# A change to a kernel

A Trainium2 kernel in raw Bass. Each change is traced through the code before it is run; then its result is given, and at the end why.

## The inputs

The reference program's inputs, by name, type and shape:

~~~text
x: float32 [16, 112, 256]
ctx_1024: float32 [16, 375, 256]
mask_Bx1xSxS2_ff1: float32 [16, 1, 112, 375]
g_xattn: float32 [2]
g_ffn: float32 [2]
L0_xattn_Wq: float32 [256, 1024]
L0_xattn_Wk: float32 [256, 1024]
L0_xattn_Wv: float32 [256, 1024]
L0_xattn_Wo: float32 [1024, 256]
L0_xattn_bo: float32 [256]
L0_ffn_w_gate: float32 [768, 256]
L0_ffn_w_up: float32 [768, 256]
L0_ffn_w_down: float32 [256, 768]
L1_xattn_wq_w: float32 [256, 256]
L1_xattn_wq_b: float32 [256]
L1_xattn_wk_w: float32 [256, 256]
L1_xattn_wk_b: float32 [256]
L1_xattn_wv_w: float32 [256, 256]
L1_xattn_wv_b: float32 [256]
L1_xattn_wo_w: float32 [256, 256]
L1_xattn_wo_b: float32 [256]
L1_ffn_norm_weight: float32 [256]
L1_ffn_router_w: float32 [8, 256]
L1_ffn_sw1: float32 [256, 1024]
L1_ffn_sb1: float32 [1024]
L1_ffn_sw2: float32 [1024, 256]
L1_ffn_sb2: float32 [256]
L1_ffn_ew1: float32 [8, 256, 1024]
L1_ffn_eb1: float32 [8, 1024]
L1_ffn_ew2: float32 [8, 1024, 256]
L1_ffn_eb2: float32 [8, 256]
~~~

## The kernel

This version passes the check below. Parts that the changes do not touch are left out, as marked.

~~~python
import concourse.bass as bass
from concourse import mybir
from contextlib import ExitStack
F32 = mybir.dt.float32
# ... lines 5 to 10 stand in the diff
B, S, D, NC = 16, 112, 256, 375
T = B * S
KD = D // 128
NKV, KV = 3, 125
H = 16
DH0, DH1 = 64, 16
IN0 = H * DH0
CK0 = IN0 // 128
FF0 = 768
OC0 = FF0 // 128
FF1 = 1024
HC1 = FF1 // 128
E = 8
MAXT = (2 * T + E * 127) // 128
ROW = D + 1 + E
PACK = 7
NPACK = (MAXT + PACK - 1) // PACK
W1N, W2N = KD * FF1, HC1 * D
WN = W1N + W2N
CH, LB = 1024, 3
QBLK = 32
TG = 4
NG = B // TG
GW = TG * S
NP = H // 2
WS = 32.0
# ... lines 37 to 42 stand in the diff
class Chain:
    def __init__(self, eng, sem):
        self.eng, self.sem, self.n = eng, sem, 0
    def __call__(self, instruction):
        self.n += 1
        instruction.then_inc(self.sem, 1)
        self.eng.wait_ge(self.sem, self.n)
def make_allocators(nc, ctx):
    def sb(name, shape, dt=F32):
        return ctx.enter_context(nc.sbuf_tensor(name, shape, dt))
    def ps(name, shape, dt=F32):
        return ctx.enter_context(nc.psum_tensor(name, shape, dt))
    def sem(name):
        return ctx.enter_context(nc.semaphore(name))
    return sb, ps, sem
def clear_semaphores(nc):
    used = sorted(nc.released_uncleared_semaphores)
    with nc.Block() as block:
        @block.gpsimd
        def _(pool):
            nc.gpsimd.sem_clear(range(used[0], used[-1] + 1))
def setup_phase(nc, A, x_res, ident32, ident16, gates, x_in, g_in):
    with ExitStack() as ctx:
        sb, ps, sem = make_allocators(nc, ctx)
        zeroed, made = sem("id_zeroed"), sem("id_made")
        block = ctx.enter_context(nc.Block())
        @block.sync
        def _(sp):
            sp.dma_start(x_res[:], A["x"].rearrange("(t p) d -> p t d", p=S)).then_inc(x_in, 16)
            for i, name in enumerate(("g_xattn", "g_ffn")):
# ... lines 73 to 81 left out
def norm_phase(nc, tag, x_res, ident32, xh, xl, n_out=None, rms_w=None, quant=None, weights=((), 0), start=None,
               quantiser=None):
    with ExitStack() as ctx:
        sb, ps, sem = make_allocators(nc, ctx)
# ... lines 86 to 93 left out
        amax, inv = sb(f"{tag}_amax", [128, 2]), sb(f"{tag}_inv", [128, 1])
        tp = ps(f"{tag}_tp", [128, 4, 512])
        loads, stage_cols = weights
        SB = 3
        stage = sb(f"{tag}_stage", [128, SB, stage_cols]) if loads else None
        arrived = [sem(f"{tag}_w_in{i}") for i in range(SB)]
        scaled, w_hi, w_lo, rms_in, tanh_done = (sem(f"{tag}_{n}") for n in (
            "scaled", "w_hi", "w_lo", "rms_in", "tanh_done"))
        chain, var_ready, std_ready = sem(f"{tag}_chain"), sem(f"{tag}_var_ready"), sem(f"{tag}_std_ready")
        xn_ready, transposed, hi_done, lo_done = (sem(f"{tag}_{n}") for n in
                                                  ("xn_ready", "transposed", "hi_done", "lo_done"))
        amax_part, amax_all = sem(f"{tag}_amax_part"), sem(f"{tag}_amax_all")
        norms = 1 if rms_w is None else 2
        if quantiser is not None:
            quantiser.allocate(sb, ps, sem)
        block = ctx.enter_context(nc.Block())
        @block.sync
        def _(sp):
# ... lines 112 to 115 left out
            for i, (src, hi, lo) in enumerate(loads):
                wait(sp, w_lo, i - (SB - 1))
                sp.dma_start(stage[:, i % SB, 0:hi.free_size()].rearrange("p (a b) -> p a b", a=src.shape[1]),
                             src).then_inc(arrived[i % SB], 16)
        @block.vector
        def _(dve):
            link = Chain(dve, chain)
            def statistics(src, epsilon, ms):
                for t in range(B):
                    last = nc.vector.bn_stats(stats[:, t, :], src[:, t, :])
# ... lines 126 to 147 left out
            statistics(x_res, 1e-5, False)
            for t in range(B):
                last = nc.vector.tensor_scalar(xn[:, t, :], x_res[:, t, :], mv[:, t, 0:1], rstd[:, t:t + 1],
                                               ALU.subtract, ALU.mult)
# ... lines 152 to 160 left out
            if quant is not None:
                link(last)
                nc.vector.tensor_reduce(amax[0:S, 0:1], xn[:], AX.XY, ALU.max,
                                        apply_absolute_value=True).then_inc(amax_part, 1)
# ... lines 165 to 169 left out
                nc.vector.tensor_scalar(xn[:], xn[:], -MAGIC, None, ALU.add).then_inc(xn_ready, B)
            for j in range(NG * KD):
                g, k = j // KD, j % KD
                dve.wait_ge(hi_done, j + 1)
                nc.vector.tensor_tensor(xl[:, k, g * GW:(g + 1) * GW], tp[:, j % 4, 0:GW],
                                        xh[:, k, g * GW:(g + 1) * GW], ALU.subtract).then_inc(lo_done, 1)
# ... lines 176 to 178 left out
        def _(pool):
            for i, (src, hi, lo) in enumerate(loads):
                pool.wait_ge(w_hi, i + 1)
                nc.gpsimd.tensor_tensor(lo, stage[:, i % SB, 0:hi.free_size()], hi, ALU.subtract).then_inc(w_lo, 1)
            if quant is not None:
                quantiser.divide(pool)
                pool.wait_ge(amax_part, 1)
                nc.gpsimd.partition_all_reduce(amax[:, 1:2], amax[:, 0:1], 128,
                                               bass.bass_isa.ReduceOp.max).then_inc(amax_all, 1)
                quantiser.multiply(pool)
        @block.scalar
        def _(act):
            def split(i):
                src, hi, lo = loads[i]
                st = stage[:, i % SB, 0:hi.free_size()]
                act.wait_ge(arrived[i % SB], 16 * (i // SB + 1))
                nc.scalar.activation(st, st, ACT.Copy, scale=WS).then_inc(scaled, 1)
                act.wait_ge(scaled, i + 1)
                nc.scalar.activation(hi, st, ACT.Copy).then_inc(w_hi, 1)
# ... lines 198 to 207 left out
            if start is not None:
                _, g_in, gates, tanh_g = start
                act.wait_ge(g_in, 32)
                nc.scalar.activation(tanh_g[:], gates[:], ACT.Tanh).then_inc(tanh_done, 1)
            for j in range(NG * KD):
                g, k = j // KD, j % KD
                act.wait_ge(transposed, j + 1)
                nc.scalar.activation(xh[:, k, g * GW:(g + 1) * GW], tp[:, j % 4, 0:GW],
                                     ACT.Copy).then_inc(hi_done, 1)
# ... lines 217 to 219 left out
        def _(pe):
            for j in range(NG * KD):
                g, k = j // KD, j % KD
                pe.wait_ge(xn_ready, TG * (g + 1))
# ... lines 224 to 233 left out
def products(nc, out, pairs):
    n = len(pairs)
    for i, (wh, wl, mh, ml) in enumerate(pairs):
        nc.tensor.matmul(out, wh, mh, start=(i == 0), stop=False)
        nc.tensor.matmul(out, wh, ml, start=False, stop=False)
        last = nc.tensor.matmul(out, wl, mh, start=False, stop=(i == n - 1))
    return last
def attention0_phase(nc, A, x_res, xh, xl, ident32, tanh_g, ctx16, start):
    SC = float(DH0) ** -0.5 / (WS * WS)
    PW = 384
    with ExitStack() as ctx:
        sb, ps, sem = make_allocators(nc, ctx)
# ... lines 246 to 256 left out
        gate = sb("a0_gate", [S, 1])
# ... lines 258 to 276 left out
        (ctx_in, bo_in, zeroed, ctx_hi, ctx_lo, scored, max_ready, exp_done,
         p_transposed, pt_hi, pt_lo, pv_done, job_done, job_hi, job_lo,
         o_ready, chain, bo_scaled, bo_added, ctx_kept) = (sem(f"a0_{n}") for n in names)
# ... lines 280 to 287 left out
        G = B * NP
# ... lines 289 to 314 left out
        def _(pe):
            def project(name, b, bank):
# ... lines 317 to 342 left out
                last.then_inc(job_done, 1)
            def job(name, b):
                i = NUMBER[name, b]
                wait(pe, job_lo, i - 1)
                if name == "K0":
                    pe.wait_ge(ctx_lo, b + 1)
                if name == "OT0":
                    pe.wait_ge(o_ready, 2 * b + 1)
                if name == "OT1":
                    pe.wait_ge(o_ready, 2 * b + 2)
                if name == "W":
                    pe.wait_ge(job_lo, NUMBER["OT1", b] + 1)
                project(name, b, i % 2)
            def scores(g):
# ... lines 357 to 360 left out
                for n, (q, k) in enumerate(((qh, kh), (qh, kl), (ql, kh))):
                    for i in range(2):
                        r = slice(64 * i, 64 * i + 64)
                        mm = nc.tensor.matmul(ps_s[:, i, 0:NC], q[r, c, p, :], k[r, c, p, :],
                                              start=(n == 0), stop=(n == 2))
                        if n == 2:
                            mm.then_inc(scored, 1)
            def transposes(g):
                for i in range(2):
                    pe.wait_ge(exp_done, 2 * g + i + 1)
                    wait(pe, pt_lo, 2 * (g - 1) + i + 1)
                    for t in range(NKV):
                        mm = nc.tensor.transpose(ps_t[:, i, t * S:(t + 1) * S],
                                                 p32[:, g % 2, i, t * KV:t * KV + 128], ident32[0:S, 0:S])
                    mm.then_inc(p_transposed, 1)
# ... lines 376 to 407 left out
        def _(act):
            def high(name, b):
                i = NUMBER[name, b]
                bank, c = i % 2, b % 2
                act.wait_ge(job_done, i + 1)
# ... lines 413 to 425 left out
            def exponentials(g):
                for i in range(2):
                    act.wait_ge(max_ready, 2 * g + i + 1)
                    h = 2 * (g % NP) + i
                    nc.scalar.activation(p32[:, g % 2, i, 0:NC], ps_s[0:S, i, 0:NC], ACT.Exp,
                                         bias=nb[:, g % 2, i:i + 1], scale=SC,
                                         accum_out=rsum[:, h:h + 1]).then_inc(exp_done, 1)
            def transposed_high(g):
                for i in range(2):
                    act.wait_ge(p_transposed, 2 * g + i + 1)
                    wait(act, pv_done, 2 * (g - 2) + i + 1)
                    nc.scalar.activation(pt[:, g % 2, i, 0, :, 0:S], ps_t[0:KV, i, 0:NKV * S].rearrange(
                        "p (t s) -> p t s", t=NKV), ACT.Copy).then_inc(pt_hi, 1)
            act.wait_ge(ctx_in, 16)
            nc.scalar.activation(cx[:, 0, 0, :, :], ctx32[:], ACT.Copy).then_inc(ctx_hi, 1)
# ... lines 441 to 443 left out
            for g in range(SLOTS):
                js = [j for j in slot_jobs(g) if j[0] != "W"]
                if 0 <= g - 1 < G:
# ... lines 447 to 449 left out
                if g < G:
# ... lines 451 to 454 left out
        def _(pool):
# ... lines 456 to 458 left out
            for b in range(B):
                nc.gpsimd.tensor_tensor(x_res[:, b, :], x_res[:, b, :], bo_g[:], ALU.add).then_inc(bo_added, 1)
            for b in range(1, B):
                c = b % 2
                pool.wait_ge(ctx_in, 16 * b + 16)
                if b >= 2:
                    pool.wait_ge(job_done, NUMBER["V12", b - 2] + 1)
                    pool.wait_ge(job_done, NUMBER["K7", b - 2] + 1)
# ... lines 467 to 469 left out
                nc.gpsimd.tensor_tensor(cx[:, c, 1, :, :], ctx32[:], cx[:, c, 0, :, :], ALU.subtract).then_inc(ctx_lo, 1)
        @block.vector
        def _(dve):
            link = Chain(dve, chain)
            def low(name, b):
                i = NUMBER[name, b]
                bank, c = i % 2, b % 2
                if name == "W":
                    dve.wait_ge(job_done, i + 1)
                    nc.vector.scalar_tensor_tensor(out=x_res[:, b, :], in0=ps_j[0:S, bank, 0:D], scalar=gate[:],
                                                   in1=x_res[:, b, :], op0=ALU.mult, op1=ALU.add).then_inc(job_lo, 1)
                    return
                dve.wait_ge(job_hi, HI_NUMBER[name, b] + 1)
                if name[0] == "V":
                    h, t = int(name[1]), int(name[2])
                    hc = slice(h * 512, (h + 1) * 512)
                    last = nc.vector.tensor_tensor(vl[:, t, hc], ps_j[0:KV, bank, :], vh[:, t, hc], ALU.subtract)
                elif name[0] == "K":
                    p = int(name[1])
                    last = nc.vector.tensor_tensor(kl[:, c, p, :], ps_j[:, bank, 0:NC], kh[:, c, p, :], ALU.subtract)
                elif name[0] == "Q":
                    p = 4 * int(name[1])
                    last = nc.vector.tensor_tensor(
                        ql[:, c, p:p + 4, 0:S], ps_j[:, bank, 0:4 * S].rearrange("p (h s) -> p h s", h=4),
                        qh[:, c, p:p + 4, 0:S], ALU.subtract)
                else:
                    k = 4 * int(name[2])
                    last = nc.vector.tensor_tensor(flat(otl[:, k:k + 4, :]), ps_j[:, bank, 0:4 * S],
                                                   flat(oth[:, k:k + 4, :]), ALU.subtract)
# ... lines 499 to 505 left out
            def transposed_low(g):
                for i in range(2):
                    dve.wait_ge(pt_hi, 2 * g + i + 1)
                    nc.vector.tensor_tensor(pt[:, g % 2, i, 1, :, 0:S], ps_t[0:KV, i, 0:NKV * S].rearrange(
                        "p (t s) -> p t s", t=NKV), pt[:, g % 2, i, 0, :, 0:S], ALU.subtract).then_inc(pt_lo, 1)
            def normalise(g):
                b, half = g // NP, (g % NP) // 4
                hh = slice(8 * half, 8 * half + 8)
# ... lines 514 to 519 left out
                    rinv[:, hh].unsqueeze(2).to_broadcast([S, 8, DH0]), ALU.mult).then_inc(o_ready, 1)
            dve.wait_ge(ctx_hi, 1)
            nc.vector.tensor_tensor(cx[:, 0, 1, :, :], ctx32[:], cx[:, 0, 0, :, :], ALU.subtract).then_inc(ctx_lo, 1)
            dve.wait_ge(bo_in, 16)
            nc.vector.tensor_scalar(bo_g[:], bo[:], tanh_g[0:S, 0:1], None, ALU.mult).then_inc(bo_scaled, 1)
            link(nc.vector.tensor_scalar(gate[:], tanh_g[0:S, 0:1], 1.0 / (WS * WS), None, ALU.mult))
            dve.wait_ge(zeroed, 4)
            for name, b in FIRST:
                low(name, b)
            dve.wait_ge(bo_added, B)
            for g in range(SLOTS):
                js = slot_jobs(g)
                if g < G:
                    maxima(g)
                for name, b in js[:1]:
                    low(name, b)
                if 0 <= g - 1 < G:
                    transposed_low(g - 1)
                if 0 <= g - 2 < G and (g - 2) % 4 == 3:
                    normalise(g - 2)
                for name, b in js[1:]:
                    low(name, b)
def feed_forward0_phase(nc, A, x_res, xh, xl, ident32, tanh_g):
    with ExitStack() as ctx:
        sb, ps, sem = make_allocators(nc, ctx)
        wup, wgt = (sb(f"f0_{n}", [128, 2, KD, FF0], F16) for n in ("wup", "wgt"))
        wdn = sb("f0_wdn", [128, 2, OC0, D], F16)
        sx = sb("f0_sx", [128, 1])
# ... lines 548 to 715 stand in the diff
        self.nc, self.A, self.out, self.ident32 = nc, A, (wup, wgt, wdn), ident32
    def allocate(self, sb, ps, sem):
        NU, ND = OC0 * D, KD * FF0
        self.cols = (slice(0, NU), slice(NU, 2 * NU), slice(2 * NU, 2 * NU + ND))
        self.w, self.q = sb("qw_w", [128, 2 * NU + ND]), sb("qw_q", [128, 2 * NU + ND])
        self.bmax, self.bscale, self.binv = (sb(f"qw_{n}", [128, (2 * NU + ND) // QBLK])
                                             for n in ("bmax", "bscale", "binv"))
        self.magic = sb("qw_magic", [128, 1])
        self.tp = ps("qw_tp", [128, 4, 512])
        self.w_in = [sem(f"qw_w_in{m}") for m in range(3)]
        (self.chain, self.scales, self.divided, self.rounded, self.whole, self.ready, self.transposed, self.hi_done,
         self.lo_done) = (sem(f"qw_{n}") for n in ("chain", "scales", "divided", "rounded", "whole", "ready",
                                                   "transposed", "hi_done", "lo_done"))
        self.groups = []
        for m in range(2):
            for k in range(KD):
                for o0 in range(0, OC0, 3):
                    self.groups.append((m, k, o0 * 128, [m * NU + o * D + k * 128 for o in range(o0, o0 + 3)]))
        for k in range(OC0):
            self.groups.append((2, k, 0, [2 * NU + o * FF0 + k * 128 for o in range(KD)]))
    def blocks(self, a, m):
        return a[:, self.cols[m]].rearrange("p (n b) -> p n b", b=QBLK)
    def per_block(self, a, m):
        c = self.cols[m]
        return a[:, c.start // QBLK:c.stop // QBLK]
    def spread(self, a, m):
        one = self.per_block(a, m)
        return one.unsqueeze(2).to_broadcast([128, one.shape[1], QBLK])
    def load(self, sp):
        for m, name in enumerate(self.NAMES):
# ... lines 746 to 748 left out
    def block_scales(self, dve):
        link = Chain(dve, self.chain)
        link(self.nc.vector.memset(self.magic[:], MAGIC))
        for m in range(3):
            dve.wait_ge(self.w_in[m], 16)
            bmax, bscale, binv = (self.per_block(a, m) for a in (self.bmax, self.bscale, self.binv))
            link(self.nc.vector.tensor_reduce(bmax, self.blocks(self.w, m), AX.X, ALU.max,
                                              apply_absolute_value=True))
# ... lines 757 to 763 left out
    def add_magic(self, act, m):
        act.wait_ge(self.divided, m + 1)
        c = self.cols[m]
        self.nc.scalar.activation(self.q[:, c], self.q[:, c], ACT.Identity, bias=self.magic[:]
                                  ).then_inc(self.rounded, 1)
    def integers(self, dve):
        for m in range(3):
            dve.wait_ge(self.rounded, m + 1)
            c = self.cols[m]
            self.nc.vector.tensor_scalar(self.q[:, c], self.q[:, c], -MAGIC, 7.0, ALU.add, ALU.min
# ... lines 774 to 779 left out
    def transpose(self, pe):
        for n, (m, k, c0, srcs) in enumerate(self.groups):
            pe.wait_ge(self.ready, m + 1)
            wait(pe, self.lo_done, n - 3)
            for i, s in enumerate(srcs):
                mm = self.nc.tensor.transpose(self.tp[:, n % 4, i * 128:(i + 1) * 128], self.q[:, s:s + 128],
                                              self.ident32[:])
            mm.then_inc(self.transposed, 1)
    def high(self, act):
        for n, (m, k, c0, srcs) in enumerate(self.groups):
            w = 128 * len(srcs)
            act.wait_ge(self.transposed, n + 1)
            self.nc.scalar.activation(self.out[m][:, 0, k, c0:c0 + w], self.tp[:, n % 4, 0:w], ACT.Copy, scale=WS
                                      ).then_inc(self.hi_done, 1)
    def low(self, dve):
        for n, (m, k, c0, srcs) in enumerate(self.groups):
            w = 128 * len(srcs)
            dve.wait_ge(self.hi_done, n + 1)
            self.nc.vector.scalar_tensor_tensor(out=self.out[m][:, 1, k, c0:c0 + w], in0=self.tp[:, n % 4, 0:w],
                                                scalar=WS, in1=self.out[m][:, 0, k, c0:c0 + w], op0=ALU.mult,
                                                op1=ALU.subtract).then_inc(self.lo_done, 1)
def attention1_phase(nc, A, x_res, xh, xl, ident32, ident16, tanh_g, ctx16, xg, out, kept, cleared):
    SC = float(DH1) ** -0.5 / (WS * WS)
# ... lines 803 to 805 left out
    VW = DH1 + 1
    PW = 384
    with ExitStack() as ctx:
        sb, ps, sem = make_allocators(nc, ctx)
        wq, wk, wv, wo = (sb(f"a1_{n}", [128, 2, KD, D], F16) for n in ("wq", "wk", "wv", "wo"))
        norm_phase(nc, "n2", x_res, ident32, xh, xl, weights=([
# ... lines 812 to 815 left out
        bias = sb("a1_bias", [128, 3, KD])
        bias_q = sb("a1_bias_q", [128, 2, KD])
        bo, bo_g = sb("a1_bo", [S, D]), sb("a1_bo_g", [S, D])
        gate = sb("a1_gate", [S, 1])
        own = sb("a1_own", [128, 2])
        neg16 = sb("a1_neg16", [128, 128], F16)
        cx = sb("a1_cx", [128, 2, 2, KD, NC], F16)
        kh, kl = sb("a1_kh", [128, 2, KD, NC], F16), sb("a1_kl", [128, 2, KD, NC], F16)
        q32 = sb("a1_q32", [128, 2, KD, S])
        qh, ql = sb("a1_qh", [128, 2, 2, KD, 128], F16), sb("a1_ql", [128, 2, 2, KD, 128], F16)
        vh, vl = sb("a1_vh", [KV, 2, NKV, H, VW], F16), sb("a1_vl", [KV, 2, NKV, H, VW], F16)
# ... lines 827 to 843 left out
        (small_in, zeroed, own_made, scored, masked, max_ready, exp_done, p_transposed, pt_hi, hi_taken, pt_lo,
         pv_done, job_done, q_masked, job_hi, job_lo, o_ready, chain, bias_ready, bo_scaled, bo_added,
         zeros_made) = (sem(f"a1_{n}") for n in names)
        ctx_in = [sem(f"a1_ctx_in{i}") for i in range(2)]
        mask_in = [sem(f"a1_mask_in{i}") for i in range(2)]
        FIRST = [("K0", 0), ("Q", 0), ("K1", 0), ("V0", 0), ("V1", 0)]
        JOBS = [("K0", 1), ("K1", 1), ("OT", -1), ("W", -1), ("Q", 1), ("V0", 1), ("V1", 1), None]
        G = B * NP
# ... lines 852 to 868 left out
        def _(sp):
            def load(b):
                if b >= 2:
                    sp.wait_ge(job_done, NUMBER["V1", b - 2] + 1)
# ... lines 873 to 882 left out
            def keep(b):
                sp.wait_ge(job_lo, NUMBER["W", b] + 1)
                sp.dma_start(out[b], x_res[:, b, :]).then_inc(kept, 16)
# ... lines 886 to 892 left out
        def _(pe):
            def job(name, b):
                i, c = NUMBER[name, b], b % 2
                wait(pe, job_lo, i)
                if name == "K0":
                    pe.wait_ge(ctx_in[c], 16 * (b // 2 + 1))
                if name == "OT":
                    pe.wait_ge(o_ready, b + 1)
                if name[0] == "V":
                    h = int(name[1])
                    hc = slice(h * HD, (h + 1) * HD)
                    for t in range(NKV):
                        kt = slice(t * KV, (t + 1) * KV)
                        last = products(nc, ps_j[0:KV, t * HD:(t + 1) * HD], [
                            (cx[:, c, 0, k, kt], cx[:, c, 1, k, kt], wv[:, 0, k, hc], wv[:, 1, k, hc])
                            for k in range(KD)])
                elif name[0] == "K":
                    h = int(name[1])
                    last = products(nc, ps_j[:, 0:NC], [
                        (wk[:, 0, k, h * 128:(h + 1) * 128], wk[:, 1, k, h * 128:(h + 1) * 128],
                         cx[:, c, 0, k, :], cx[:, c, 1, k, :]) for k in range(KD)])
                elif name == "Q":
                    for h in range(KD):
                        last = products(nc, ps_j[:, h * S:(h + 1) * S], [
                            (wq[:, 0, k, h * 128:(h + 1) * 128], wq[:, 1, k, h * 128:(h + 1) * 128],
                             xh[:, k, b * S:(b + 1) * S], xl[:, k, b * S:(b + 1) * S]) for k in range(KD)])
                elif name == "OT":
                    for k in range(KD):
                        last = nc.tensor.transpose(ps_j[:, k * S:(k + 1) * S], on[:, k * 128:(k + 1) * 128],
                                                   ident32[0:S, 0:S])
                else:
                    last = products(nc, ps_j[0:S, 0:D], [
                        (oth[:, k, :], otl[:, k, :], wo[:, 0, k, :], wo[:, 1, k, :]) for k in range(KD)])
                last.then_inc(job_done, 1)
            def scores(g):
# ... lines 928 to 931 left out
                for n, (q, k) in enumerate(((qh, kh), (qh, kl), (ql, kh))):
                    for i in range(2):
                        r = 2 * (p % 4 // 2) + i
                        rows = slice(32 * r, 32 * r + 32)
                        mm = nc.tensor.matmul(ps_s[:, i, 0:NC], q[rows, c, p % 2, half, :], k[rows, c, half, :],
                                              start=(n == 0), stop=(n == 2))
                        if n == 2:
                            mm.then_inc(scored, 1)
            def transposes(g):
                wait(pe, pt_lo, g - 1)
                for i in range(2):
                    pe.wait_ge(exp_done, 2 * g + i + 1)
                    for t in range(NKV):
                        mm = nc.tensor.matmul(ps_t[:, 2 * (g % 2) + i, t * S:(t + 1) * S],
                                              p32[:, g % 2, i, t * KV:t * KV + 128], ident32[0:S, 0:S],
                                              start=(t == 0), stop=(t == NKV - 1), is_transpose=True)
                mm.then_inc(p_transposed, 1)
            def take_high(g):
                pe.wait_ge(pt_hi, g + 1)
                for i in range(2):
                    mm = nc.tensor.matmul(ps_t[:, 2 * (g % 2) + i, 0:NKV * S], neg16[0:KV, :],
                                          pt[:, g % 2, 0, i, :, 0:S], start=False, stop=True, skip_group_check=True)
                mm.then_inc(hi_taken, 1)
            def weighted_values(g):
# ... lines 956 to 963 left out
                for i, h in enumerate(heads(p)):
                    mm = products(nc, ps_o[:, h * VW:(h + 1) * VW], [
# ... lines 966 to 983 left out
        def _(act):
            def high(name, b):
# ... lines 986 to 997 left out
                elif name == "Q":
                    for par in range(2):
                        for k in range(KD):
                            nc.scalar.activation(q32[:, par, k, :], ps_j[:, k * S:(k + 1) * S], ACT.Identity,
                                                 bias=bias_q[:, par, k:k + 1], scale=own[:, par:par + 1]
# ... lines 1003 to 1005 left out
                else:
                    for k in range(KD):
                        last = nc.scalar.activation(oth[:, k, :], ps_j[:, k * S:(k + 1) * S], ACT.Identity,
                                                    bias=bias[:, 2, k:k + 1])
                    last.then_inc(job_hi, 1)
            def exponentials(g):
                for i in range(2):
                    act.wait_ge(max_ready, 2 * g + i + 1)
                    nc.scalar.activation(p32[:, g % 2, i, 0:NC], s2[:, g % 2, i, :], ACT.Exp,
                                         bias=nb[:, g % 2, i:i + 1], scale=-1.0).then_inc(exp_done, 1)
# ... lines 1016 to 1132 left out
def moe_front_phase(nc, A, x_full, xh, xl, ident32, tanh_g, w1, w2, tile_expert, tile_hot, tile_b1, xg, out, kept,
# ... lines 1134 to 1136 left out
    SHARED = E - 1
    with ExitStack() as ctx:
        sb, ps, sem = make_allocators(nc, ctx)
# ... lines 1140 to 1156 left out
        before, ones = sb("m_before", [S, 128], F16), sb("m_ones", [S, 128], F16)
# ... lines 1158 to 1167 left out
        gate = sb("m_gate", [S, 1])
# ... lines 1169 to 1200 left out
        def staged(c):
            e, q = source(c)
            st = stage[:, c % LB, :]
            return st if q < KD else st.rearrange("p (j n) -> p j n", n=D)
        def scale_of(c):
            e, q = source(c)
            return nws[:, q:q + 1] if q < KD else WS
# ... lines 1208 to 1256 left out
        def _(pe):
            def transpose(g):
# ... lines 1259 to 1262 left out
                for k in range(KD):
                    j = g * KD + k
                    wait(pe, x_lo, j - 3)
                    for i in range(TG):
                        mm = nc.tensor.transpose(p2[:, j % 4, i * S:(i + 1) * S],
                                                 norm[:, g * TG + i, k * 128:(k + 1) * 128], ident32[0:S, 0:S])
                    mm.then_inc(x_transposed, 1)
            def route():
                pe.wait_ge(rw_ready, 1)
                pe.wait_ge(x_lo, NG * KD)
                for t in range(B):
# ... lines 1274 to 1278 left out
                    mm = nc.tensor.matmul(px[0:S, 0, c:c + 2 * E], xh[:, 1, tt], wide[1], start=False, stop=True)
                mm.then_inc(logits, 1)
            def rank():
                pe.wait_ge(consts, 6)
                pe.wait_ge(both_ready, 1)
                for i, m in enumerate((before, ones)):
                    mm = nc.tensor.matmul(px[:, 1, i * B * E:(i + 1) * B * E], m[:],
                                          both[:].rearrange("p t e -> p (t e)"), start=True, stop=True)
                mm.then_inc(ranked, 1)
            def move_weights():
                pe.wait_ge(wts_ready, 1)
                pe.wait_ge(chain, COUNTED)
                for g in range(NG):
                    wait(pe, wt_lo, g - 1)
                    for i in range(TG):
                        mm = nc.tensor.transpose(px[0:E, g % 2, i * S:(i + 1) * S], wts[:, g * TG + i, :],
# ... lines 1295 to 1306 left out
            def second(n):
# ... lines 1308 to 1317 left out
                for i in range(TG):
                    ii, r = slice(i * S, (i + 1) * S), n % RING
                    for part, (a, b) in enumerate(((hh, 0), (hh, 1), (hl, 0))):
                        mm = nc.tensor.matmul(p2[0:S, i, 0:D], a[:, r, ii], w2[:, SHARED, j, b, :],
                                              start=(j == 0 and part == 0), stop=False)
                    if j == HC1 - 1:
                        for part, (a, b) in enumerate(((0, 0), (0, 1), (1, 0))):
                            mm = nc.tensor.matmul(p2[0:S, i, 0:D], wT[:, a, g * TG + i, :], b2[:, b], start=False,
# ... lines 1326 to 1341 left out
        def _(act):
# ... lines 1343 to 1354 left out
            def hidden(n):
# ... lines 1356 to 1358 left out
                nc.scalar.activation(h32[:, n % 2, :], p1[:, n % 2, 0:GW], ACT.Relu, bias=b1[:, E, j:j + 1],
                                     scale=1.0 / WS).then_inc(relu_done, 1)
# ... lines 1361 to 1582 left out
def routed_experts_phase(nc, w1, w2, tile_expert, tile_hot, tile_b1, xg, out, ident32):
    XR, HR, YR = 3, 3, 3
    LAG = 2
    with ExitStack() as ctx:
        sb, ps, sem = make_allocators(nc, ctx)
# ... lines 1588 to 1753 left out
        sb, ps, sem = make_allocators(nc, ctx)
# ... lines 1755 to 1764 left out
        sb, ps, sem = make_allocators(nc, ctx)
        x_full = sb("x_res", [S, B, ROW])
        x_res = x_full[:, :, 0:D]
        ident32, ident16 = sb("ident32", [128, 128]), sb("ident16", [128, 128], F16)
        gates, tanh_g = sb("gates", [128, 4]), sb("tanh_g", [128, 4])
        xh, xl = sb("xh", [128, KD, T], F16), sb("xl", [128, KD, T], F16)
# ... lines 1771 to 1815 left out
~~~

## The check

Each version is built for the chip and then run in the instruction-level simulator with its race detector on. The run must end, and the outputs must be finite and agree with the reference within bounds. A version can fail by a data race, a semaphore race, a deadlock, NaN or inf, wrong values, a read of memory that it has not written, or a refusal by the build. The simulator fills memory that was never written with NaN and refuses most reads of bytes that still belong to an earlier tile.

## Change 1, to the kernel above

~~~diff
--- before.py
+++ after.py
@@ -5,6 +5,7 @@
 F16 = mybir.dt.float16
 U32 = mybir.dt.uint32
 I32 = mybir.dt.int32
+I16, U16 = mybir.dt.int16, mybir.dt.uint16
 ALU = mybir.AluOpType
 ACT = mybir.ActivationFunctionType
 AX = mybir.AxisListType
@@ -37,6 +38,7 @@
 MAGIC = 12582912.0
 QMAX = 32767.0
 UQ = 65536.0
+AHEAD = 4
 def wait(eng, sem, n):
     if not (isinstance(n, int) and n <= 0):
         eng.wait_ge(sem, n)
@@ -548,168 +550,170 @@
         norm_phase(nc, "n1", x_res, ident32, xh, xl, quant=sx,
                    quantiser=WeightQuantiser(nc, A, wup, wgt, wdn, ident32))
         U, G = sb("f0_U", [128, OC0, T]), sb("f0_G", [128, OC0, T])
-        sg_t = sb("f0_sig", [128, 2, T])
-        gmx, omx = sb("f0_gmx", [128, NG, 2]), sb("f0_omx", [128, 2, OC0])
+        u_int, g_int = sb("f0_ui", [128, OC0, T], I16), sb("f0_gi", [128, OC0, T], I16)
+        sig, sig_int = sb("f0_sig", [128, 2, T]), sb("f0_si", [128, 2, T], U16)
+        halves = U[:].rearrange("p o t -> p (o t)").bitcast(F16).rearrange("p (a g o t) -> p a g o t", a=2, g=NG, o=OC0)
+        oh, ol = halves[:, 0], halves[:, 1]
+        gmx, omx = sb("f0_gmx", [128, 2, NG]), sb("f0_omx", [128, 2, OC0])
         gate = sb("f0_gate", [S, 1])
-        m_c, m_neg = sb("f0_mc", [128, 1]), sb("f0_mneg", [128, 1])
         mx = sb("f0_mx", [128, 8])
         am = sb("f0_am", [128, 8])
         sc = sb("f0_sc", [128, 16])
-        oh, ol = sb("f0_oh", [128, NG, OC0, GW], F16), sb("f0_ol", [128, NG, OC0, GW], F16)
         pj, po = ps("f0_pj", [128, 6, 512]), ps("f0_po", [128, 2, 512])
-        names = ("job_done", "copied", "reduced", "mx_part", "mx_all", "chain", "scal", "g_rounded", "g_int",
-                 "sig_done", "u_rounded", "t_done", "g2_rounded", "w_done", "o_rounded", "o_split", "down_done",
-                 "x_done", "sig_raw", "g2_int", "o_hi")
-        (job_done, copied, reduced, mx_part, mx_all, chain, scal, g_rounded, g_int, sig_done, u_rounded, t_done,
-         g2_rounded, w_done, o_rounded, o_split, down_done, x_done,
-         sig_raw, g2_int, o_hi) = (sem(f"f0_{n}") for n in names)
-        NJ = 2 * OC0
+        names = ("job_done", "copied", "reduced", "mx_part", "mx_all", "chain", "scal", "g_rounded", "sig_raw",
+                 "sig_rounded", "gated", "u_rounded", "g2_rounded", "multiplied", "o_rounded", "o_hi", "o_split",
+                 "down_done", "x_done")
+        (job_done, copied, reduced, mx_part, mx_all, chain, scal, g_rounded, sig_raw, sig_rounded, gated, u_rounded,
+         g2_rounded, multiplied, o_rounded, o_hi, o_split, down_done, x_done) = (sem(f"f0_{n}") for n in names)
+        NJ = NG * OC0
         KU = 1.0 / WS
+        GATE, UP, GATED, OUT = range(4)
         block = ctx.enter_context(nc.Block())
+        def job(n):
+            m, r = divmod(n, NJ)
+            g, o = divmod(r, OC0)
+            return m, g, o
         @block.tensor
         def _(pe):
-            def group(g):
-                for j in range(NJ):
-                    w, o = (wup, wgt)[j // OC0], j % OC0
-                    wait(pe, copied, g * NJ + (j - 5))
-                    mm = products(nc, pj[:, j % 6, 0:GW], [
-                        (w[:, 0, k, o * 128:(o + 1) * 128], w[:, 1, k, o * 128:(o + 1) * 128],
-                         xh[:, k, bass.ds(g * GW, GW)], xl[:, k, bass.ds(g * GW, GW)]) for k in range(KD)])
-                    mm.then_inc(job_done, 1)
-            group(0)
-            with pe.Fori(1, NG) as g:
-                group(g)
+            for n in range(2 * NJ):
+                m, g, o = job(n)
+                w = (wgt, wup)[m]
+                wait(pe, copied, n - 5)
+                products(nc, pj[:, n % 6, 0:GW], [
+                    (w[:, 0, k, o * 128:(o + 1) * 128], w[:, 1, k, o * 128:(o + 1) * 128],
+                     xh[:, k, g * GW:(g + 1) * GW], xl[:, k, g * GW:(g + 1) * GW]) for k in range(KD)]
+                ).then_inc(job_done, 1)
             for t in range(B):
-                g = t // TG
+                g, i = divmod(t, TG)
                 pe.wait_ge(o_split, g + 1)
-                if t >= 2:
-                    pe.wait_ge(x_done, t - 1)
-                i = t % TG
-                mm = products(nc, po[0:S, t % 2, 0:D], [
+                wait(pe, x_done, t - 1)
+                products(nc, po[0:S, t % 2, 0:D], [
                     (oh[:, g, o, i * S:(i + 1) * S], ol[:, g, o, i * S:(i + 1) * S],
-                     wdn[:, 0, o, :], wdn[:, 1, o, :]) for o in range(OC0)])
-                mm.then_inc(down_done, 1)
-        def gate_sigmoid(act, o):
-            act.wait_ge(g_int, o + 1)
-            if o >= 2:
-                act.wait_ge(t_done, o - 1)
-            nc.scalar.activation(sg_t[:, o % 2, :], G[:, o, :], ACT.Sigmoid, scale=sc[:, 3:4]).then_inc(sig_raw, 1)
-            act.wait_ge(sig_raw, o + 1)
-            nc.scalar.activation(sg_t[:, o % 2, :], sg_t[:, o % 2, :], ACT.Identity, bias=m_c[:], scale=UQ
-                                 ).then_inc(sig_done, 1)
+                     wdn[:, 0, o, :], wdn[:, 1, o, :]) for o in range(OC0)]).then_inc(down_done, 1)
         @block.scalar
         def _(act):
-            with act.Fori(0, NG) as g:
-                for j in range(NJ):
-                    dst, o = (U, G)[j // OC0], j % OC0
-                    act.wait_ge(job_done, g * NJ + (j + 1))
-                    nc.scalar.activation(dst[:, o, bass.ds(g * GW, GW)], pj[:, j % 6, 0:GW], ACT.Copy
-                                         ).then_inc(copied, 1)
-            act.wait_ge(scal, 1)
+            def take(n):
+                m, g, o = job(n)
+                act.wait_ge(job_done, n + 1)
+                nc.scalar.activation((G, U)[m][:, o, g * GW:(g + 1) * GW], pj[:, n % 6, 0:GW], ACT.Copy
+                                     ).then_inc(copied, 1)
+            def round_gate(o):
+                if o == 0:
+                    act.wait_ge(scal, 1)
+                nc.scalar.activation(g_int[:, o, :], G[:, o, :], ACT.Copy, scale=sc[:, 2:3]).then_inc(g_rounded, 1)
+            def sigmoid(o):
+                act.wait_ge(g_rounded, o + 1)
+                wait(act, sig_rounded, o - 1)
+                nc.scalar.activation(sig[:, o % 2, :], g_int[:, o, :], ACT.Sigmoid, scale=sc[:, 3:4]
+                                     ).then_inc(sig_raw, 1)
+            for n in range(NJ + AHEAD):
+                take(n)
+            extra = [(f, o) for o in range(OC0) for f in (round_gate, sigmoid)]
+            for n in range(NJ + AHEAD, 2 * NJ):
+                take(n)
+                if extra:
+                    f, o = extra.pop(0)
+                    f(o)
+            for f, o in extra:
+                f(o)
+            act.wait_ge(scal, 3)
             for o in range(OC0):
-                nc.scalar.activation(G[:, o, :], G[:, o, :], ACT.Identity, bias=m_c[:], scale=sc[:, 2:3]
-                                     ).then_inc(g_rounded, 1)
-                if o >= 1:
-                    gate_sigmoid(act, o - 1)
-            gate_sigmoid(act, OC0 - 1)
-            act.wait_ge(scal, 2)
-            for o in range(OC0 + 1):
-                if o < OC0:
-                    nc.scalar.activation(G[:, o, :], G[:, o, :], ACT.Identity, bias=m_c[:], scale=sc[:, 5:6]
-                                         ).then_inc(g2_rounded, 1)
-                if o >= 1:
-                    act.wait_ge(g2_rounded, o)
-                    nc.scalar.activation(G[:, o - 1, :], G[:, o - 1, :], ACT.Identity, bias=m_neg[:]
-                                         ).then_inc(g2_int, 1)
-            act.wait_ge(scal, 3)
+                nc.scalar.activation(g_int[:, o, :], G[:, o, :], ACT.Copy, scale=sc[:, 5:6]).then_inc(g2_rounded, 1)
+            act.wait_ge(scal, 4)
             for g in range(NG):
                 cc = slice(g * GW, (g + 1) * GW)
-                nc.scalar.activation(G[:, :, cc], G[:, :, cc], ACT.Identity, bias=m_c[:], scale=sc[:, 7:8]
-                                     ).then_inc(o_rounded, 1)
+                nc.scalar.activation(u_int[:, :, cc], G[:, :, cc], ACT.Copy, scale=sc[:, 7:8]).then_inc(o_rounded, 1)
                 act.wait_ge(o_rounded, g + 1)
-                nc.scalar.activation(oh[:, g, :, :], G[:, :, cc], ACT.Identity, bias=m_neg[:]).then_inc(o_hi, 1)
+                nc.scalar.activation(oh[:, g], u_int[:, :, cc], ACT.Copy).then_inc(o_hi, 1)
         @block.gpsimd
         def _(pool):
-            for n in range(3):
-                k = 2 if n == 0 else 1
+            for n, c in enumerate((GATE, UP, GATED, OUT)):
                 pool.wait_ge(mx_part, n + 1)
-                c = (0, 2, 3)[n]
-                nc.gpsimd.partition_all_reduce(am[:, c:c + k], mx[:, c:c + k], 128, bass.bass_isa.ReduceOp.max
+                nc.gpsimd.partition_all_reduce(am[:, c:c + 1], mx[:, c:c + 1], 128, bass.bass_isa.ReduceOp.max
                                                ).then_inc(mx_all, 1)
-                if n == 0:
-                    pool.wait_ge(scal, 1)
+                if c == UP:
+                    pool.wait_ge(scal, 2)
                     for o in range(OC0):
-                        nc.gpsimd.tensor_scalar(U[:, o, :], U[:, o, :], sc[:, 1:2], MAGIC, ALU.mult, ALU.add
+                        nc.gpsimd.tensor_scalar(u_int[:, o, :], U[:, o, :], sc[:, 1:2], None, ALU.mult
                                                 ).then_inc(u_rounded, 1)
-        def gated(dve, link, o):
-            dve.wait_ge(sig_done, o + 1)
-            st = sg_t[:, o % 2, :]
-            link(nc.vector.tensor_scalar(st, st, -MAGIC, UQ - 1.0, ALU.add, ALU.min))
-            nc.vector.tensor_tensor(G[:, o, :], st, G[:, o, :], ALU.mult).then_inc(t_done, 1)
-            dve.wait_ge(t_done, o + 1)
-            link(nc.vector.tensor_reduce(omx[:, 0, o:o + 1], G[:, o, :], AX.X, ALU.max, apply_absolute_value=True))
-        def add_down(dve, g):
-            for t in range(g * TG, (g + 1) * TG):
-                dve.wait_ge(down_done, t + 1)
-                nc.vector.scalar_tensor_tensor(out=x_res[:, t, :], in0=po[0:S, t % 2, 0:D], scalar=gate[:],
-                                               in1=x_res[:, t, :], op0=ALU.mult, op1=ALU.add).then_inc(x_done, 1)
         @block.vector
         def _(dve):
             link = Chain(dve, chain)
-            nc.vector.memset(m_c[:], MAGIC)
-            nc.vector.memset(m_neg[:], -MAGIC)
-            with dve.Fori(0, NG) as g:
-                for i, src in enumerate((U, G)):
-                    dve.wait_ge(copied, g * NJ + (i + 1) * OC0)
-                    nc.vector.tensor_reduce(gmx[:, bass.ds(g, 1), i:i + 1].rearrange("p a b -> p (a b)"),
-                                            src[:, :, bass.ds(g * GW, GW)], AX.XY, ALU.max,
-                                            apply_absolute_value=True).then_inc(reduced, 1)
-            dve.wait_ge(reduced, 2 * NG)
-            nc.vector.tensor_reduce(mx[:, 0:2], gmx[:].rearrange("p g i -> p i g"), AX.X, ALU.max
-                                    ).then_inc(mx_part, 1)
-            dve.wait_ge(mx_all, 1)
+            def largest(n):
+                m, g = divmod(n, NG)
+                dve.wait_ge(copied, (n + 1) * OC0)
+                nc.vector.tensor_reduce(gmx[:, m, g:g + 1], (G, U)[m][:, :, g * GW:(g + 1) * GW], AX.XY, ALU.max,
+                                        apply_absolute_value=True).then_inc(reduced, 1)
+            def largest_of_all(m):
+                dve.wait_ge(reduced, (m + 1) * NG)
+                nc.vector.tensor_reduce(mx[:, m:m + 1], gmx[:, m, :], AX.X, ALU.max).then_inc(mx_part, 1)
             def scale_of(raw_max, unit, scale, inv):
                 link(nc.vector.tensor_tensor(sc[:, 15:16], raw_max, unit, ALU.mult))
                 link(nc.vector.tensor_scalar(scale, sc[:, 15:16], 1.0 / QMAX, 1e-12, ALU.mult, ALU.max))
                 link(nc.vector.reciprocal(sc[:, 14:15], scale))
-                link(nc.vector.tensor_tensor(inv, sc[:, 14:15], unit, ALU.mult))
+                return nc.vector.tensor_tensor(inv, sc[:, 14:15], unit, ALU.mult)
+            def gated_product(o):
+                dve.wait_ge(sig_raw, o + 1)
+                nc.vector.tensor_scalar(sig_int[:, o % 2, :], sig[:, o % 2, :], UQ, UQ - 1.0, ALU.mult, ALU.min
+                                        ).then_inc(sig_rounded, 1)
+                dve.wait_ge(sig_rounded, o + 1)
+                nc.vector.tensor_tensor(G[:, o, :], sig_int[:, o % 2, :], g_int[:, o, :], ALU.mult).then_inc(gated, 1)
+                dve.wait_ge(gated, 2 * o + 1)
+                nc.vector.tensor_reduce(omx[:, 0, o:o + 1], G[:, o, :], AX.X, ALU.max, apply_absolute_value=True
+                                        ).then_inc(gated, 1)
+            def product(o):
+                dve.wait_ge(g2_rounded, o + 1)
+                dve.wait_ge(u_rounded, o + 1)
+                nc.vector.tensor_tensor(G[:, o, :], u_int[:, o, :], g_int[:, o, :], ALU.mult).then_inc(multiplied, 1)
+                dve.wait_ge(multiplied, 2 * o + 1)
+                nc.vector.tensor_reduce(omx[:, 1, o:o + 1], G[:, o, :], AX.X, ALU.max, apply_absolute_value=True
+                                        ).then_inc(multiplied, 1)
+            def add_down(g):
+                for t in range(g * TG, (g + 1) * TG):
+                    dve.wait_ge(down_done, t + 1)
+                    nc.vector.scalar_tensor_tensor(out=x_res[:, t, :], in0=po[0:S, t % 2, 0:D], scalar=gate[:],
+                                                   in1=x_res[:, t, :], op0=ALU.mult, op1=ALU.add).then_inc(x_done, 1)
+            for n in range(NG):
+                largest(n)
+            largest_of_all(GATE)
             link(nc.vector.tensor_scalar(sc[:, 0:1], sx[:], KU, None, ALU.mult))
-            scale_of(am[:, 0:1], sc[:, 0:1], sc[:, 4:5], sc[:, 1:2])
-            scale_of(am[:, 1:2], sc[:, 0:1], sc[:, 3:4], sc[:, 2:3])
+            dve.wait_ge(mx_all, 1)
+            link(scale_of(am[:, GATE:GATE + 1], sc[:, 0:1], sc[:, 3:4], sc[:, 2:3]))
             nc.vector.tensor_scalar(sc[:, 9:10], sc[:, 3:4], 1.0 / UQ, None, ALU.mult).then_inc(scal, 1)
-            for o in range(OC0):
-                dve.wait_ge(g_rounded, o + 1)
-                nc.vector.tensor_scalar(G[:, o, :], G[:, o, :], -MAGIC, None, ALU.add).then_inc(g_int, 1)
-                if o >= 1:
-                    gated(dve, link, o - 1)
-            gated(dve, link, OC0 - 1)
-            nc.vector.tensor_reduce(mx[:, 2:3], omx[:, 0, :], AX.X, ALU.max).then_inc(mx_part, 1)
+            largest(NG)
+            largest(NG + 1)
+            gated_product(0)
+            largest(NG + 2)
+            gated_product(1)
+            largest(NG + 3)
+            largest_of_all(UP)
+            gated_product(2)
             dve.wait_ge(mx_all, 2)
-            scale_of(am[:, 2:3], sc[:, 9:10], sc[:, 6:7], sc[:, 5:6])
+            scale_of(am[:, UP:UP + 1], sc[:, 0:1], sc[:, 4:5], sc[:, 1:2]).then_inc(scal, 1)
+            for o in range(3, OC0):
+                gated_product(o)
+            dve.wait_ge(gated, 2 * OC0)
+            nc.vector.tensor_reduce(mx[:, GATED:GATED + 1], omx[:, 0, :], AX.X, ALU.max).then_inc(mx_part, 1)
+            dve.wait_ge(scal, 2)
+            dve.wait_ge(mx_all, 3)
+            link(scale_of(am[:, GATED:GATED + 1], sc[:, 9:10], sc[:, 6:7], sc[:, 5:6]))
             nc.vector.tensor_tensor(sc[:, 10:11], sc[:, 6:7], sc[:, 4:5], ALU.mult).then_inc(scal, 1)
             for o in range(OC0):
-                dve.wait_ge(g2_int, o + 1)
-                dve.wait_ge(u_rounded, o + 1)
-                nc.vector.scalar_tensor_tensor(out=G[:, o, :], in0=U[:, o, :], scalar=-MAGIC, in1=G[:, o, :],
-                                               op0=ALU.add, op1=ALU.mult).then_inc(w_done, 1)
-                dve.wait_ge(w_done, o + 1)
-                last = nc.vector.tensor_reduce(omx[:, 1, o:o + 1], G[:, o, :], AX.X, ALU.max,
-                                               apply_absolute_value=True)
-            link(last)
-            nc.vector.tensor_reduce(mx[:, 3:4], omx[:, 1, :], AX.X, ALU.max).then_inc(mx_part, 1)
-            dve.wait_ge(mx_all, 3)
-            scale_of(am[:, 3:4], sc[:, 10:11], sc[:, 8:9], sc[:, 7:8])
-            link(nc.vector.tensor_scalar(gate[:], sc[0:S, 8:9], tanh_g[0:S, 2:3], KU, ALU.mult, ALU.mult))
-            nc.vector.tensor_copy(sc[:, 11:12], sc[:, 10:11]).then_inc(scal, 1)
+                product(o)
+            dve.wait_ge(multiplied, 2 * OC0)
+            nc.vector.tensor_reduce(mx[:, OUT:OUT + 1], omx[:, 1, :], AX.X, ALU.max).then_inc(mx_part, 1)
+            dve.wait_ge(scal, 3)
+            dve.wait_ge(mx_all, 4)
+            link(scale_of(am[:, OUT:OUT + 1], sc[:, 10:11], sc[:, 8:9], sc[:, 7:8]))
+            nc.vector.tensor_scalar(gate[:], sc[0:S, 8:9], tanh_g[0:S, 2:3], KU, ALU.mult, ALU.mult).then_inc(scal, 1)
+            dve.wait_ge(scal, 4)
             for g in range(NG):
-                cc = slice(g * GW, (g + 1) * GW)
                 dve.wait_ge(o_hi, g + 1)
-                nc.vector.scalar_tensor_tensor(out=ol[:, g, :, :], in0=G[:, :, cc], scalar=-MAGIC,
-                                               in1=oh[:, g, :, :], op0=ALU.add, op1=ALU.subtract
-                                               ).then_inc(o_split, 1)
+                nc.vector.tensor_tensor(ol[:, g], u_int[:, :, g * GW:(g + 1) * GW], oh[:, g], ALU.subtract
+                                        ).then_inc(o_split, 1)
                 if g >= 1:
-                    add_down(dve, g - 1)
-            add_down(dve, NG - 1)
+                    add_down(g - 1)
+            add_down(NG - 1)
 class WeightQuantiser:
     NAMES = ("L0_ffn_w_up", "L0_ffn_w_gate", "L0_ffn_w_down")
     def __init__(self, nc, A, wup, wgt, wdn, ident32):
~~~

### Trace

1. Hunks.
- Hunk 1 adds `I16, U16`. Hunk 2 adds `AHEAD = 4`.
- Hunk 3, allocations: new `u_int`, `g_int` (I16), `sig_int` (U16); `sg_t` becomes `sig`. `oh`, `ol` become F16 views of `U`. `gmx` is now [128, 2, NG]. `m_c` and `m_neg` go. The semaphores are renamed and `NJ = NG * OC0` = 24.
- PE: 48 unrolled jobs, gate first, bank `n % 6`; the down loop keeps `po[t % 2]`.
- ACT: `take`, `round_gate`, `sigmoid`, then conversions into `g_int`, `u_int`, `oh`.
- POOL: four single-column all-reduces, and `tensor_scalar` from `U` into `u_int`.
- DVE: `largest`, `gated_product`, `product`, `add_down`; `scale_of` returns its last instruction unlinked.

2. Space per partition. Added: `u_int` and `g_int`, 6·1792·2 = 21504 bytes each, and `sig_int` 7168, together 50176. Removed: `oh` and `ol`, 43008. Net growth is 7168. Printed live tensors: `x_full` 16960, `xh`+`xl` 14336, identities 768, three weights 18432, `U`+`G` 86016, `sig` 14336, new integers 50176, about 201 KB or 196.3 KiB. The Trainium skill, "SBUF — State Buffer", gives about 208 KiB usable. Lines 1771 to 1815 are left out, so the total cannot be completed. The view is 10752 fp32 = 21504 F16 = 2·4·6·448, which matches.

3. PE and `take`. Job n waits `copied >= n - 5`. Job 6 needs 1 (take 0, bank 0), job 30 needs 25 (take 24, bank 0), job 47 needs 42 (take 41, bank 5). `take(n)` waits `job_done >= n + 1`. Bank reuse is closed by `wait(pe, copied, n - 5)`.

4. Is `G` complete when it is reduced and rounded? `largest(n)` waits `copied >= 6(n+1)`: n=0 needs 6, n=3 needs 24, n=7 needs 48, the total. `round_gate(0)` waits `scal >= 1`. That increment follows `mx_all >= 1`, `mx_part`, `reduced >= 4` and `copied >= 24`. All copies into `G` therefore precede the first round.

5. Deadlock in the interleave? ACT runs takes 0 to 27, then takes 28 to 39 each followed by one extra (rg0, s0, …, rg5, s5), then takes 40 to 47.
- `sigmoid(o)` waits `sig_rounded >= o - 1`. s2 (after take 33) needs gated_product(0), s3 (after take 35) needs (1), s4 (after take 37) needs (2), s5 (after take 39) needs (3).
- DVE runs `largest(NG)` (copied 30) and `largest(NG + 1)` (copied 36, take 35) before `gated_product(0)`.
- ACT order: take28, rg0, take29, s0, take30, rg1, take31, s1, take32, rg2, take33, s2. The extras number 12 and follow takes 28 to 39, so s2 is index 5, after take 33, as listed.
- At s2, o=2, the line `wait(act, sig_rounded, o - 1)` waits for `sig_rounded >= 1`. At that point ACT has issued takes 0 to 33, so `copied` is at most 34.

6. Who can raise `sig_rounded`? Only `gated_product`, in `tensor_scalar(sig_int...).then_inc(sig_rounded, 1)`. The DVE stream reads `largest(NG)`, `largest(NG + 1)`, `gated_product(0)`. `largest(5)` executes `dve.wait_ge(copied, (n + 1) * OC0)` = (5+1)·6 = 36. Check of the job numbering: n=5 gives m=1, g=1, which is U group 1, jobs 24+6 to 24+11 = 30 to 35, so 36 is the right count. `copied` is incremented only in `take`, on ACT. Takes 34 and 35 stand behind s2 in the ACT program.

7. Can either engine run past its wait? The Trainium skill, "PSUM — Partial Sum Buffer", states that the ScalarE and VectorE queues are strict FIFO. ACT is held at s2 with `copied` = 34 and `sig_rounded` = 0. DVE is held at `copied >= 36` before its first `gated_product`. Recheck of the offset: `for n in range(NJ + AHEAD)` covers 0 to 27, and in the second loop `take(n)` comes before the pop. Extra index k follows take 28+k. `extra` is ordered o-major, so rg0=0, s0=1, rg1=2, s1=3, rg2=4, s2=5, and s2 follows take 33. `wait` skips only n <= 0, so s0 (−1) and s1 (0) pass while s2 (1) waits. The two engines wait on each other, 34 < 36, on every schedule. PE finishes jobs up to 39 (needs `copied >= 34`) and stops at job 40. POOL stops at `mx_part >= 2`.

8. Anything met before that point?
- `sc` accesses: `sc[:, 0:1]` is linked. In `scale_of` three instructions are linked and the fourth is linked by the caller for GATE, so `sc[:, 2:3]` and `sc[:, 3:4]` are complete before the `scal` increment.
- `am[:, 0:1]` is read after `mx_all >= 1`. POOL reads `mx[:, 0:1]` after `mx_part >= 1`, the column written by `largest_of_all(GATE)`.
- `sigmoid(o)` reads `g_int[:, o]` after `g_rounded >= o + 1`. s0 and s1 write different slots of `sig`.
- `largest(4)` reads U columns 0:448, while takes 30 to 33 write columns 448:896 of each row, which are disjoint.
- Whether the activations accept I16 outputs and inputs, and whether GpSimd accepts an I16 output from an fp32 input, the Trainium skill does not say. All these operands are in SBUF, so no PSUM rule applies. A refusal is possible but not shown.

9. The remaining places, briefly.
- Further on, s4 needs gated_product(2), which follows `largest(NG + 3)` and its `copied >= 48`, while s4 sits after take 37. The same cycle appears again there.
- `scal` has four DVE increments against waits 1 to 4. `dve.wait_ge(scal, 2)` and `dve.wait_ge(scal, 3)` order the reuse of `sc[:, 14:16]`.
- `oh` overwrites `U` after `scal >= 4`, which follows every `product` and hence `u_rounded >= 6`, so POOL's reads of `U` are finished.
- The second write of `g_int` follows `scal >= 3`, after `gated >= 12`.
- Down loop: t=2 waits `x_done >= 1` for bank 0. `add_down(0)` follows `o_split` = 2 and feeds t=2 and t=3. This part closes.
- Rounding now depends on the conversion mode and lacks a clamp, which matters only if the run ends.

10. Weighing. The cycle of steps 5 to 7 between `wait(act, sig_rounded, o - 1)` at o=2 and `dve.wait_ge(copied, 36)` in `largest(NG + 1)` is certain on every schedule. No race was found ahead of it. A build refusal over space or the 16-bit integer operands would come earlier, but it is only possible, and the printed lines do not establish it. The forecast is a deadlock in the feed-forward phase.

Verdict before the run: it deadlocks (chance of passing: 2 in 100).

### Result

The version deadlocked.

~~~text
DeadlockException: Deadlock detected!
simulate(): machine quiescent with 68 timeline(s) still parked — deadlock:
  core 0 I-12974: parked on SemWait { wait: SyncWait { sync_type: semaphore, id: 173, ant_name: Some("f0_copied"), wait_mode: sem_ge_imm, wait_value: Some(35), wait_reg: None }, receive_overhead_ns: 29 }
  core 0 I-129
~~~

## Trying a fix

Step 7, with step 9 for its repeat: the printed `f0_copied` wait for 35 is PE's `wait(pe, copied, n - 5)` at job 40, stranded because ACT holds `copied` at 34. The ACT and DVE waits of the cycle are not printed; the message is cut at `I-129`.

~~~diff
--- before.py
+++ after.py
@@ -682,14 +682,16 @@
             nc.vector.tensor_scalar(sc[:, 9:10], sc[:, 3:4], 1.0 / UQ, None, ALU.mult).then_inc(scal, 1)
             largest(NG)
+            gated_product(0)
             largest(NG + 1)
-            gated_product(0)
+            gated_product(1)
+            gated_product(2)
+            gated_product(3)
             largest(NG + 2)
-            gated_product(1)
             largest(NG + 3)
             largest_of_all(UP)
-            gated_product(2)
+            gated_product(4)
             dve.wait_ge(mx_all, 2)
             scale_of(am[:, UP:UP + 1], sc[:, 0:1], sc[:, 4:5], sc[:, 1:2]).then_inc(scal, 1)
-            for o in range(3, OC0):
+            for o in range(5, OC0):
                 gated_product(o)
             dve.wait_ge(gated, 2 * OC0)
~~~

`gated_product(0)` now needs only the sigmoid after take 29. `largest(NG + 1)` needs take 35, which precedes the third sigmoid wait. Products 1 to 3 release sigmoids 3 to 5 before DVE asks for 42 and 48 copies. Each product still runs once, in order, so the counts of `gated` and `sig_rounded` hold. Space is unchanged. The remaining risk is wrong values from the 16-bit conversions, which the deadlock hid; it is moderate. Chance of passing: 84 in 100.

The patched version passed the check.

The run confirms that the reordered DVE calls cure the deadlock and that the 16-bit conversions stay within the bounds; the patched version was not run on a chip. The "third sigmoid wait" of the try is the wait of `sigmoid(3)`, the second wait on `sig_rounded` that is issued; the first, that of `sigmoid(2)`, stands before take 35 and is released by `gated_product(0)`. Every hunk of the change stays. Given up is some room to start POOL's rounding of `U` early: `gated_product(2)` and `(3)` now stand ahead of `largest_of_all(UP)`, and `(4)` ahead of the UP `scale_of`.

## Why change 1 failed

The rule comes from the code: a wait on one engine must not stand ahead of the work that the other engine needs before it can raise the awaited count.

Before the change ACT finished every copy into `U` and `G` before `act.wait_ge(scal, 1)`, so none stood behind a sigmoid's wait for DVE.

A chip would hang too (not run): the Trainium skill, "PSUM — Partial Sum Buffer", states that the ScalarE and VectorE queues are strict FIFO, so neither wait can be passed.

The trace in hindsight. Steps 5 to 7 decided it, and step 7's stop of PE at job 40 fits the run.

Step 9 is false in part: "`dve.wait_ge(scal, 3)` order the reuse of `sc[:, 14:16]`". The link on the GATED `scale_of` orders that reuse; this wait orders the write of `sc[:, 10:11]` before its read. Step 9 also missed the cycle at `sigmoid(3)`: after take 35 it needs `gated_product(1)`, behind `copied >= 42`. It missed the one at `sigmoid(5)` as well: after take 39 it needs `gated_product(3)`, behind `copied >= 48`. Its "lacks a clamp" holds only for the I16 conversions: the write of `sig_int` keeps the `ALU.min` with `UQ - 1.0`, and the change removed no clamp.

Step 2's net growth of 7168 bytes leaves out the removal of `m_c` and `m_neg`, four bytes each per partition. Its total counted only printed tensors and stayed open for the left-out lines. The build accepted the space and the 16-bit integer operands, settling steps 2 and 8. The patched version meets the bounds in the simulator; the conversion's rounding on a chip is not run.

To carry over. When a change interleaves two kinds of work on one engine and another engine consumes both, write out the producer's order and note the count reached at each of its waits. Check that the consumer's matching increment stands ahead of any wait for a higher count.
